# A change to a kernel

A Trainium2 kernel in raw Bass. Each change is traced through the code before it is run; then its result is given, and at the end why.

## The inputs

The reference program's inputs, by name, type and shape:

~~~text
x: float32 [625, 1024]
src: int32 [20000]
dst: int32 [20000]
edge_type_8: int32 [20000]
L0_gnn_W: float32 [1024, 1024]
L0_gnn_a: float32 [1, 2048]
L1_gnn_weight: float32 [8, 1024, 1024]
L1_gnn_root: float32 [1024, 1024]
L1_gnn_bias: float32 [1024]
L1_gnn_w_gate: float32 [2048, 1024]
L1_gnn_b_gate: float32 [1024]
~~~

## The kernel

This version passes the check below. Parts that the changes do not touch are left out, as marked.

~~~python
import concourse.bass as bass
from concourse import mybir
from contextlib import ExitStack
def gat_rgcn_kernel(nc, dst_cols, src_cols, type_cols, dst_units, xT, x, weights, a, bias, b_gate, counts_dram, out):
    f32 = mybir.dt.float32
    f32r = mybir.dt.float32r
    bf16 = mybir.dt.bfloat16
    f16 = mybir.dt.float16
    i32 = mybir.dt.int32
    i16 = mybir.dt.int16
    ALU = mybir.AluOpType
    ACT = mybir.ActivationFunctionType
    X = mybir.AxisListType.X
    ds = bass.ds
    N, D = x.shape
    P = 128
    KT = D // P
    NT = -(-N // P)
    NP = NT * P
    H2 = D // 2
    R = counts_dram.shape[0]
    EPS = 1e-5
    SLOPE = 0.1
    FLT_MAX = 3.4028234e38
    TILES = dst_cols.shape[1]
    DEPTH = 3
    PAIR = 2
    UNITS = dst_units.shape[0]
    WIN = P // R
    WINDOWS = NP // WIN
    HALF_W = WINDOWS // 2
    SUM_W = 5
    SPLIT = 320
    NE = N + N % 2
    NCOL = [(0, SPLIT), (SPLIT, NE - SPLIT)]
    RING = 4
    STEPS = R + 1
    ITEMS = 2 + 2 * KT
    GB = 3
    MEANS = 2 * KT
    def rows(t):
        return P if t < NT - 1 else N - P * (NT - 1)
    ctx = ExitStack()
    with ctx:
        def sem(name):
            return ctx.enter_context(nc.semaphore(name))
        def sb(name, shape, dt, where=ctx):
            return where.enter_context(nc.sbuf_tensor(name, shape, dt))
        M_hi = [sb("M_hi0", [P, KT, NP], f32r)]
        M_lo = [sb("M_lo0", [P, KT, NP], f32r)]
        w_raw = [sb(f"w_raw{b}", [P, H2], f32) for b in range(RING)]
        w_hi = [sb(f"w_hi{b}", [P, H2], f32r) for b in range(RING)]
        w_lo = [sb(f"w_lo{b}", [P, H2], f32r) for b in range(RING)]
        ident = sb("ident", [P, P], f32)
        ones = sb("ones", [P, P], f32)
        ones_r = sb("ones_r", [P, P], f32r)
        eps_col = sb("eps_col", [P, 1], f32)
        alr = sb("alr", [P, 2 * NT], f32)
        rowsum = sb("rowsum", [P, NT], f32)
        mv = sb("mv", [P, NT, 2], f32)
        rstd = sb("rstd", [P, NT], f32)
        stats = sb("stats", [P, 2, 2, 6], f32)
        with ExitStack() as counting:
            sb("under_M_lo1", [P, KT, NP], f32, counting)
            src_f = sb("src_f", [P, TILES], f32, counting)
            q_f = sb("q_f", [P, TILES], f32, counting)
            lohi_row = sb("lohi_row", [1, 2 * WINDOWS], i32, counting)
            win_base = sb("win_base", [P, WINDOWS], f32, counting)
            iota_node = sb("iota_node", [P, NP], f16, counting)
            zeros = sb("zeros", [P, P], bf16, counting)
            hot_src = sb("hot_src", [P, PAIR, DEPTH * NP], bf16, counting)
            hot_q = sb("hot_q", [P, PAIR, DEPTH * P], bf16, counting)
            with ExitStack() as setup:
                ints = sb("ints", [P, 3, TILES], i32, setup)
                iota_i = sb("iota_i", [P, NP], i32, setup)
                part_col = sb("part_col", [P, 1], f32, setup)
                win_edge = sb("win_edge", [P, 2], f32, setup)
                lohi = sb("lohi", [WINDOWS, 4], f32, setup)
            win_sb = [sb(f"win_sb{b}", [P, NP], f32, counting) for b in range(2)]
        M1 = sb("M1", [P, 2, KT, NP], f32r)
        M_lo.append(M1[:, 0, :, :])
        M_hi.append(M1[:, 1, :, :])
        h_parts = M1[:, :, :, :].rearrange("p s a b -> p s (a b)").rearrange("p s (l t n) -> p (s l) t n", l=2, t=NT)
        def h_part(low, half, t, p=P):
            return h_parts[0:p, ds(2 * half + low, 1), t, :].rearrange("p o n -> p (o n)")
        with ExitStack() as early:
            counts = sb("counts", [P, NT, R, NP], i16, early)
            counts_all = sb("counts_all", [P, NT, NP], f32, early)
            count_f = sb("count_f", [P, NT, SUM_W * WIN], f32, early)
            count_sum = sb("count_sum", [P, NT, SUM_W * WIN], f32, early)
            with ExitStack() as setup:
                type_f = sb("type_f", [P, TILES], f32, setup)
                units_i = sb("units_i", [UNITS, PAIR * P], i32, setup)
                unit_mm = sb("unit_mm", [UNITS, 2], f32, setup)
                unit_diag = sb("unit_diag", [UNITS, 2, UNITS + 1], f32, setup)
                iota_up = sb("iota_up", [P, UNITS], f32, setup)
                iota_down = sb("iota_down", [P, UNITS], f32, setup)
                reach = sb("reach", [WINDOWS, 2, UNITS], f32, setup)
            diag = sb("diag", [P, NT, P], f32, early)
            junk = sb("junk", [P, 2, H2], f32, early)
            dots = sb("dots", [P, 4 * NT], f32, early)
            a_bc = sb("a_bc", [P, 2 * D], f32, early)
            with ExitStack() as first:
                xT_raw = sb("xT_raw", [P, KT, N], f32, first)
            att = sb("att", [P, NT, NP], f32, early)
        with ExitStack() as late:
            x1_hi = sb("x1_hi", [P, NT, D], f32r, late)
# ... lines 108 to 114 left out
            with ExitStack() as agg:
                C_hi = sb("C_hi", [P, NT, NP], f32r, agg)
                inv = sb("inv", [P, NE], f32, agg)
                mt = [sb(f"mt{b}", [P, SPLIT], f32, agg) for b in range(4)]
                c16 = sb("c16", [P, NT, NP], i16, agg)
            with ExitStack() as final:
                xf = sb("xf", [P, NT, D], f32, final)
                zt = [sb(f"zt{b}", [P, H2], f32, final) for b in range(2)]
        ps = ctx.enter_context(nc.psum_tensor("ps", [P, 8 * H2], f32))
        def bank(b, p=P, c0=0, c=H2):
            return ps[0:p, b * H2 + c0:b * H2 + c0 + c]
        def pair(b, p=P):
            return ps[0:p, 2 * b * H2:2 * (b + 1) * H2]
        edges_here = sem("edges_here")
        xT_here = [sem(f"xT_here{k}") for k in range(KT)]
        a_here = sem("a_here")
        bias_here = sem("bias_here")
        x_here = sem("x_here")
        raw_here = [sem(f"raw_here{b}") for b in range(RING)]
        w_hi_done = sem("w_hi_done")
        w_lo_done = sem("w_lo_done")
        w_used = sem("w_used")
        pool_consts = sem("pool_consts")
        pool_step = sem("pool_step")
        dve_step = sem("dve_step")
        act_step = sem("act_step")
        consts_done = sem("consts_done")
        units_diag_done = sem("units_diag_done")
        units_bcast = sem("units_bcast")
        lohi_done = sem("lohi_done")
        lohi_turned = sem("lohi_turned")
        row_done = sem("row_done")
        built = [sem(f"built{s}") for s in range(PAIR)]
        slot_free = [sem(f"slot_free{s}") for s in range(PAIR)]
        window_counted = sem("window_counted")
        window_copied = sem("window_copied")
        turned = sem("turned")
        turned_read = sem("turned_read")
        flushed = sem("flushed")
        summed = sem("summed")
        xT_hi_done = sem("xT_hi_done")
        xT_lo_done = sem("xT_lo_done")
        u_ready = sem("u_ready")
        u_drained = sem("u_drained")
        h_hi_done = sem("h_hi_done")
        diag_done = sem("diag_done")
        ar_bcast = sem("ar_bcast")
        sum_done = sem("sum_done")
        leaky_done = sem("leaky_done")
# ... lines 164 to 201 left out
        SEG_W = 0
        SEG_U = 2
        SEG_G = SEG_U + 2 * STEPS
        SEGS = SEG_G + 4
        BANKS_G = NT * (SEG_G)
        def chunk_rows(n, k):
            if n < SEG_G:
                return (n // 2) * D + k * P, (n % 2) * H2
            m = n - SEG_G
            return (STEPS + 1 + (1 - m % 2)) * D + k * P, (m // 2) * H2
        def closes(n):
            return not isinstance(n, int) or n < SEG_G or n % 2 == 1
        def used_before(n):
            if not isinstance(n, int) or n < SEG_G:
                return n * (KT - 1)
            return SEG_G * (KT - 1) + (n - SEG_G) * KT - (n - SEG_G) // 2
        def filled(n):
            if not isinstance(n, int) or n < SEG_G:
                return n * NT + NT
            return BANKS_G + NT * ((n - SEG_G) // 2 + 1)
        def items(v):
            return [divmod(i, NT) for i in range(v * KT * NT // HALF_W, (v + 1) * KT * NT // HALF_W)]
        def chunk_ends(v):
            return [k for k, t in items(v) if t == NT - 1]
        block = ctx.enter_context(nc.Block())
        @block.sync
        def _(sp):
            def load_chunk(n, k, at=None, first=False):
                if not first:
                    sp.wait_ge(w_lo_done, 8 * n + k - RING + 1)
                r0, c0 = at or chunk_rows(n, k)
                sp.dma_start(w_raw[k % RING][:, :], weights[ds(r0, P), c0:c0 + H2]).then_inc(raw_here[k % RING], 16)
            def load_ahead(n, last=False):
                for k in range(KT):
                    if k < KT - RING:
                        load_chunk(n, k + RING)
                    elif not last:
                        load_chunk(n + 1, k + RING - KT)
            sp.dma_start(ints[:, 0, :], dst_cols).then_inc(edges_here, 16)
            sp.dma_start(ints[:, 1, :], src_cols).then_inc(edges_here, 16)
            sp.dma_start(ints[:, 2, :], type_cols).then_inc(edges_here, 16)
            sp.dma_start(units_i[:, :], dst_units).then_inc(edges_here, 16)
            for k in range(KT):
                if k < RING:
                    load_chunk(0, k, first=True)
                sp.dma_start(xT_raw[:, k, :], xT[k * P:(k + 1) * P, :]).then_inc(xT_here[k], 16)
            sp.dma_start(a_bc[:, :], a[0, :].partition_broadcast(P)).then_inc(a_here, 16)
            load_ahead(0)
            load_ahead(1)
            sp.wait_ge(turned_read, 2 * WINDOWS + 1)
            for m in range(NT):
                sp.dma_start(counts_dram[:, m, :, :].rearrange("r p n -> p r n"), counts[:, m, :, :]).then_inc(flushed, 16)
            sp.wait_ge(attT_lo_done, NT)
            sp.wait_ge(flushed, 16 * NT)
            sp.dma_start(u[:, 0:NT - 1, :], x[0:P * (NT - 1), :].rearrange("(t p) d -> p t d", p=P)).then_inc(x_here, 16)
            sp.dma_start(u[0:rows(NT - 1), NT - 1, :], x[P * (NT - 1):N, :]).then_inc(x_here, 16)
            sp.dma_start(bias_bc[:, :], bias.partition_broadcast(P)).then_inc(bias_here, 16)
            sp.dma_start(bg_bc[:, :], b_gate.partition_broadcast(P)).then_inc(bias_here, 16)
            sp.dma_start(c16[:, :, :], counts_dram[0, :, :, :].rearrange("m p n -> p m n")).then_inc(c16_here, 16)
            def step_loads(i, last):
                for h in range(2):
                    n = 2 * i + SEG_U + h
                    for k in range(KT - RING):
                        load_chunk(n, k + RING, at=((i + 1) * D + (k + RING) * P, h * H2))
                    for k in range(RING):
                        load_chunk(n + 1, k, at=((i + 1 + h) * D + k * P, (1 - h) * H2))
                if not last:
                    sp.wait_ge(C_ready, i + 1)
                    sp.dma_start(c16[:, :, :], counts_dram[ds(i + 1, 1), :, :, :].rearrange("o m p n -> p (o m) n"))\
                      .then_inc(c16_here, 16)
            with sp.Fori(0, R // 2 - 1) as j:
                for s in range(2):
                    step_loads(2 * j + s, False)
            step_loads(R - 2, False)
            step_loads(R - 1, True)
            for n in range(SEG_U + 2 * R, SEGS):
                load_ahead(n, last=n == SEGS - 1)
            for t in range(NT):
                sp.wait_ge(y2_done, t + 1)
                sp.dma_start(out[t * P:t * P + rows(t), :], u[0:rows(t), t, :]).then_inc(out_done, 16)
            sp.wait_ge(out_done, 16 * NT)
        @block.gpsimd
        def _(pool):
            steps = [0]
            def step(ins):
                steps[0] += 1
                ins.then_inc(pool_step, 1)
                pool.wait_ge(pool_step, steps[0])
            pool.sem_inc(m_lo_done, 4)
            pool.iota(iota_i[:, :], pattern=[[1, NP]], base=0, channel_multiplier=0).then_inc(pool_consts, 1)
            pool.iota(part_col[:, :], pattern=[[0, 1]], base=0, channel_multiplier=1,
                      allow_small_or_imprecise_dtypes=True).then_inc(pool_consts, 1)
            pool.iota(iota_up[:, :], pattern=[[1, UNITS]], base=1, channel_multiplier=0,
                      allow_small_or_imprecise_dtypes=True).then_inc(pool_consts, 1)
            pool.iota(iota_down[:, :], pattern=[[-1, UNITS]], base=1000, channel_multiplier=0,
                      allow_small_or_imprecise_dtypes=True).then_inc(pool_consts, 1)
            pool.iota(win_base[:, :], pattern=[[P, WINDOWS]], base=0, channel_multiplier=0,
                      allow_small_or_imprecise_dtypes=True).then_inc(pool_consts, 1)
            def split_chunk(n, k):
                pool.wait_ge(w_hi_done, 8 * n + k + 1)
                pool.tensor_tensor(w_lo[k % RING][:, :], w_raw[k % RING][:, :], w_hi[k % RING][:, :].bitcast(f32),
                                   ALU.subtract).then_inc(w_lo_done, 1)
            def split_ahead(n, last=False):
                for k in range(KT):
                    if k < KT - RING:
                        split_chunk(n, k + RING)
                    elif not last:
                        split_chunk(n + 1, k + RING - KT)
            def add_relations(half, v):
                pool.wait_ge(turned_read, 2 * (HALF_W * half + v + 1) + 1)
                cols = ds((HALF_W * half + v + 1 - SUM_W) * WIN, SUM_W * WIN)
                n = [(v + 1) // SUM_W * 2 * R - 2 * R]
                def ordered(ins):
                    n[0] += 1
                    ins.then_inc(summed, 1)
                    pool.wait_ge(summed, (HALF_W // SUM_W * 2 * R) * half + n[0])
                ordered(pool.tensor_copy(count_sum[:, :, :], counts[:, :, 0, cols]))
                for r in range(1, R):
                    ordered(pool.tensor_copy(count_f[:, :, :], counts[:, :, r, cols]))
                    ordered(pool.tensor_tensor(count_sum[:, :, :], count_sum[:, :, :], count_f[:, :, :], ALU.add))
                ordered(pool.tensor_copy(counts_all[:, :, cols], count_sum[:, :, :]))
            for k in range(KT):
                if k < RING:
                    split_chunk(0, k)
                pool.wait_ge(xT_hi_done, k + 1)
                pool.tensor_tensor(M_lo[0][:, k, 0:N], xT_raw[:, k, :], M_hi[0][:, k, 0:N].bitcast(f32),
                                   ALU.subtract).then_inc(xT_lo_done, 1)
            with pool.Fori(0, 2) as half:
                for v in range(HALF_W):
                    for k in chunk_ends(v):
                        split_chunk(half + (k + RING) // KT, (k + RING) % KT)
                    if v % SUM_W == SUM_W - 1:
                        add_relations(half, v)
            for t in range(NT):
                pool.wait_ge(x1_hi_done, t + 1)
                pool.tensor_tensor(x1_lo[0:rows(t), t, :], u[0:rows(t), t, :], x1_hi[0:rows(t), t, :].bitcast(f32),
                                   ALU.subtract).then_inc(x1_lo_done, 1)
            def means(i, odd, half):
                for e in range(half * MEANS // 2, (half + 1) * MEANS // 2):
                    c0, cn = NCOL[e % 2]
                    pool.wait_ge(m_hi_done, MEANS * i + e + 1)
                    pool.tensor_tensor(M_lo[1 - odd][:, e // 2, c0:c0 + cn], mt[e % 4][:, 0:cn],
                                       M_hi[1 - odd][:, e // 2, c0:c0 + cn].bitcast(f32), ALU.subtract)\
                        .then_inc(m_lo_done, 1)
            def step_work(i, odd):
                for half in range(2):
                    split_ahead(2 * i + SEG_U + half)
                    means(i, odd, half)
            with pool.Fori(0, R // 2) as j:
                for s in range(2):
                    step_work(2 * j + s, s)
# ... lines 353 to 355 left out
            for t in range(NT):
                r = slice(0, rows(t))
                if t == 0:
                    pool.wait_ge(g_drained, 3 + ITEMS * R)
                pool.tensor_tensor(xf[r, t, :], x1_hi[r, t, :].bitcast(f32), x1_lo[r, t, :].bitcast(f32), ALU.add)\
                    .then_inc(xf_done, 1)
            split_ahead(SEG_G + 1)
            for t in range(NT):
                r = slice(0, rows(t))
                pool.wait_ge(tanh_done, t + 1)
                pool.wait_ge(xf_done, t + 1)
                pool.tensor_tensor(u[r, t, :], u[r, t, :], xf[r, t, :], ALU.subtract).then_inc(d_done, 1)
            split_ahead(SEG_G + 2)
            split_ahead(SEG_G + 3, last=True)
        @block.scalar
        def _(act):
            act.sem_inc(window_copied, 1)
            act.sem_inc(turned_read, 1)
            def split_chunk(n, k, first=False):
                act.wait_ge(raw_here[k % RING], 32 * n + 16 * (k // RING) + 16)
                if not first:
                    m, j = (n, k - RING) if k >= RING else (n - 1, k + KT - RING)
                    if closes(m) and j == KT - 1:
                        act.wait_ge(u_ready, filled(m))
                    else:
                        act.wait_ge(w_used, used_before(m) + j + 1)
                nc.scalar.copy(w_hi[k % RING][:, :], w_raw[k % RING][:, :]).then_inc(w_hi_done, 1)
            def split_ahead(n, last=False):
                for k in range(KT):
                    if k < KT - RING:
                        split_chunk(n, k + RING)
                    elif not last:
                        split_chunk(n + 1, k + RING - KT)
# ... lines 389 to 393 left out
            def place(w, part):
                blocks = [(0, NT - 1), (NT - 1, NT)][part]
                act.wait_ge(turned, 2 * w + part + 1)
                nc.scalar.copy(counts[:, blocks[0]:blocks[1], :, ds(WIN * w, WIN)],
                               bank(7, c=(blocks[1] - blocks[0]) * P).rearrange("p (m d r) -> p m r d", d=WIN, r=R))\
                  .then_inc(turned_read, 1)
            with act.Fori(0, 2) as half:
                for v in range(HALF_W):
                    w = HALF_W * half + v
                    act.wait_ge(window_counted, w + 1)
                    nc.scalar.copy(win_sb[v % 2][:, :].rearrange("p (b n) -> p b n", b=2),
                                   ps[:, 5 * H2:7 * H2].rearrange("p (b n) -> p b n", b=2)[:, :, 0:SPLIT])\
                      .then_inc(window_copied, 1)
                    if v:
                        place(w - 1, 1)
                    place(w, 0)
                    if v == HALF_W - 1:
                        place(w, 1)
                    for k in chunk_ends(v):
                        split_chunk(half + (k + RING) // KT, (k + RING) % KT)
                for t in range(NT):
                    act.wait_ge(u_ready, NT * half + t + 1)
                    nc.scalar.copy(h_part(0, half, t, rows(t)), bank(t, rows(t))).then_inc(h_hi_done, 1)
            act.wait_ge(ar_bcast, 1)
            act.wait_ge(diag_done, 1)
            for t in range(NT):
                nc.scalar.activation(att[0:rows(t), t, :].rearrange("p (b n) -> p b n", b=2),
                                     ps[0:rows(t), 5 * H2:7 * H2].rearrange("p (b n) -> p b n", b=2)[:, :, 0:SPLIT],
                                     ACT.Identity, bias=alr[0:rows(t), t:t + 1]).then_inc(sum_done, 1)
            for t in range(NT):
# ... lines 424 to 439 left out
            def means(i, odd, half):
                for e in range(half * MEANS // 2, (half + 1) * MEANS // 2):
                    c0, cn = NCOL[e % 2]
                    act.wait_ge(g_drained, ITEMS * i + e + 2 + 3 + 1)
                    nc.scalar.copy(M_hi[1 - odd][:, e // 2, c0:c0 + cn], mt[e % 4][:, 0:cn]).then_inc(m_hi_done, 1)
            def step_work(i, odd):
                for half in range(2):
                    split_ahead(2 * i + SEG_U + half)
                    means(i, odd, half)
# ... lines 449 to 451 left out
            for half in range(2):
                split_ahead(SEG_U + 2 * R + half)
                for t, kh in [(t, kh) for t in range(NT) for kh in range(2)][half * NT:(half + 1) * NT]:
                    act.wait_ge(xt2_ready, 2 * (2 * t + kh) + 1)
                    nc.scalar.copy(M_hi[1][:, 4 * kh:4 * kh + 4, t * P:t * P + rows(t)],
                                   bank(5 + 2 * (2 * t + kh) % GB).rearrange("p (k n) -> p k n", k=4)[:, :, 0:rows(t)])\
                      .then_inc(xt2_hi_done, 1)
            split_ahead(SEG_G)
            for t in range(NT):
                for kh in range(2):
                    it = 2 * t + kh
                    act.wait_ge(uT_ready, it + 1)
                    nc.scalar.copy(M_hi[0][:, 4 * kh:4 * kh + 4, t * P:t * P + rows(t)],
                                   bank(5 + it % GB).rearrange("p (k n) -> p k n", k=4)[:, :, 0:rows(t)])\
                      .then_inc(uT_hi_done, 1)
            split_ahead(SEG_G + 1)
            for t in range(NT):
                nc.scalar.activation(u[0:rows(t), t, :], u[0:rows(t), t, :], ACT.Tanh).then_inc(tanh_done, 1)
            split_ahead(SEG_G + 2)
            split_ahead(SEG_G + 3, last=True)
            for t in range(NT):
                act.wait_ge(var_done, t + 1)
                nc.scalar.activation(rstd[0:rows(t), t:t + 1], mv[0:rows(t), t, 1:2], ACT.Sqrt,
                                     bias=eps_col[0:rows(t), :]).then_inc(std2_done, 1)
        @block.vector
        def _(dve):
            steps = [0]
            def step(ins):
                steps[0] += 1
                ins.then_inc(dve_step, 1)
                dve.wait_ge(dve_step, steps[0])
            v = nc.vector
            dve.sem_inc(u_drained, NT)
            dve.sem_inc(g_drained, 3)
            v.memset(ones[:, :], 1.0)
            v.memset(zeros[:, :], 0.0)
            v.memset(ones_r[:, :].bitcast(f32), 1.0)
            v.memset(eps_col[:, :], EPS)
            v.memset(rowsum[:, :], 1.0)
            v.memset(mv[:, :, :], 1.0)
            step(v.memset(dots[:, :], 0.0))
            dve.wait_ge(pool_consts, 5)
            step(v.tensor_copy(iota_node[:, :], iota_i[:, :]))
            step(v.tensor_scalar(ident[:, :], iota_node[:, 0:P], part_col[:, :], None, ALU.is_equal))
            v.tensor_scalar(win_edge[:, 0:1], part_col[:, :], float(WIN), None, ALU.mult)
            step(v.tensor_scalar(win_edge[:, 1:2], part_col[:, :], float(WIN), float(WIN - 1), ALU.mult, ALU.add))
            dve.wait_ge(edges_here, 64)
            v.tensor_reduce(unit_mm[:, 0:1], units_i[:, :], X, ALU.max)
            step(v.tensor_reduce(unit_mm[:, 1:2], units_i[:, :], X, ALU.min))
            for c in range(2):
                d = v.tensor_scalar(unit_diag[:, c, 0:UNITS], ident[0:UNITS, 0:UNITS], unit_mm[:, c:c + 1], None, ALU.mult)
            d.then_inc(units_diag_done, 1)
            v.tensor_copy(src_f[:, :], ints[:, 1, :])
            step(v.tensor_copy(q_f[:, :], ints[:, 0, :]))
            step(v.tensor_copy(type_f[:, :], ints[:, 2, :]))
            step(v.scalar_tensor_tensor(q_f[:, :], q_f[:, :], float(R), type_f[:, :], ALU.mult, ALU.add))
            dve.wait_ge(units_bcast, 1)
            step(v.scalar_tensor_tensor(reach[:, 0, :], ps[0:WINDOWS, 4 * H2:4 * H2 + UNITS], win_edge[0:WINDOWS, 0:1],
                                        iota_down[0:WINDOWS, :], ALU.is_ge, ALU.mult))
            step(v.scalar_tensor_tensor(reach[:, 1, :], ps[0:WINDOWS, 5 * H2:5 * H2 + UNITS], win_edge[0:WINDOWS, 1:2],
                                        iota_up[0:WINDOWS, :], ALU.is_le, ALU.mult))
            step(v.tensor_reduce(lohi[:, 0:2], reach[:, :, :], X, ALU.max))
            step(v.tensor_scalar(lohi[:, 2:3], lohi[:, 0:1], -1.0, 1000.0, ALU.mult, ALU.add))
            v.tensor_scalar(lohi[:, 3:4], lohi[:, 2:3], 1.0, lohi[:, 1:2], ALU.add, ALU.max).then_inc(lohi_done, 1)
            dve.wait_ge(lohi_turned, 1)
            v.tensor_copy(lohi_row[:, 0:WINDOWS], ps[0:1, 6 * H2:6 * H2 + WINDOWS])
            v.tensor_copy(lohi_row[:, WINDOWS:2 * WINDOWS], ps[0:1, 7 * H2:7 * H2 + WINDOWS]).then_inc(row_done, 1)
            dve.wait_ge(row_done, 1)
            turn = dve.alloc_register("dve_turn")
            dve.reg_mov(turn, 0)
            with dve.Fori(0, 2) as half:
                for v_ in range(HALF_W):
                    w = HALF_W * half + v_
                    lo = dve.value_load(lohi_row[0:1, ds(w, 1)], min_val=0, max_val=UNITS - 1)
                    hi = dve.value_load(lohi_row[0:1, ds(w + WINDOWS, 1)], min_val=1, max_val=UNITS)
                    with dve.Fori(lo, hi) as unit:
                        dve.reg_add(turn, turn, 1)
                        n = dve.snap(turn, min_val=1, max_val=WINDOWS * UNITS)
                        for s in range(PAIR):
                            col = ds(unit * PAIR + s, 1)
                            dve.wait_ge(slot_free[s], n)
                            v.tensor_scalar(hot_src[:, s, ds((n % DEPTH) * NP, NP)], iota_node[:, :], src_f[:, col], None, ALU.is_equal)
                            v.tensor_scalar(hot_q[:, s, ds((n % DEPTH) * P, P)], iota_node[:, 0:P], win_base[:, ds(w, 1)], q_f[:, col],
                                            ALU.add, ALU.is_equal).then_inc(built[s], 1)
                for t in range(NT):
                    r = slice(0, rows(t))
                    dve.wait_ge(h_hi_done, NT * half + t + 1)
                    if t == 0:
                        dve.wait_ge(a_here, 16)
                    for lr in range(2):
                        v.scalar_tensor_tensor(junk[r, lr, :], bank(t, rows(t)), 1.0, a_bc[r, ds(half * H2 + lr * D, H2)],
                                               ALU.mult, ALU.mult, accum_out=dots[r, ds(half * 2 * NT + lr * NT + t, 1)])
                    v.tensor_tensor(h_part(1, half, t, rows(t)), bank(t, rows(t)), h_part(0, half, t, rows(t)).bitcast(f32),
                                    ALU.subtract).then_inc(u_drained, 1)
                    dve.wait_ge(u_drained, NT * half + t + 1 + NT)
            step(v.tensor_tensor(alr[:, :], dots[:, 0:2 * NT], dots[:, 2 * NT:4 * NT], ALU.add))
            for t in range(NT):
                d = v.tensor_scalar(diag[:, t, :], ident[:, :], alr[:, NT + t:NT + t + 1], None, ALU.mult)
            d.then_inc(diag_done, 1)
            for t in range(NT):
                r = slice(0, rows(t))
                dve.wait_ge(sum_done, t + 1)
                v.scalar_tensor_tensor(att[r, t, :], att[r, t, :], SLOPE, att[r, t, :], ALU.mult, ALU.max)\
                    .then_inc(leaky_done, 1)
            dve.wait_ge(summed, 2 * HALF_W // SUM_W * 2 * R)
            for t in range(NT):
                r = slice(0, rows(t))
# ... lines 559 to 561 left out
            dve.wait_ge(att_done, NT)
            step(v.tensor_scalar(rowsum[:, :], rowsum[:, :], EPS, None, ALU.add))
            step(v.reciprocal(rowsum[:, :], rowsum[:, :]))
            for t in range(NT):
# ... lines 566 to 570 left out
            def elu_start(t):
                r = slice(0, rows(t))
                dve.wait_ge(hp_ready, t + 1)
                v.tensor_scalar(et[t % 2][r, :], pair(t % 3, rows(t)), rowsum[r, t:t + 1], 0.0, ALU.mult, ALU.min)\
                    .then_inc(elu_in, 1)
                v.tensor_scalar(gt[t % 2][r, :], pair(t % 3, rows(t)), rowsum[r, t:t + 1], 0.0, ALU.mult, ALU.max)\
                    .then_inc(hp_read, 1)
            def elu_end(t):
                r = slice(0, rows(t))
                dve.wait_ge(elu_exp, t + 1)
                dve.wait_ge(hp_read, t + 1)
                step(v.scalar_tensor_tensor(gt[t % 2][r, :], et[t % 2][r, :], -1.0, gt[t % 2][r, :], ALU.add, ALU.add))
                step(v.tensor_tensor(u[r, t, :], gt[t % 2][r, :], u[r, t, :], ALU.add))
                for c in range(2):
                    s_ = v.bn_stats(stats[r, t % 2, c, :], u[r, t, c * H2:(c + 1) * H2])
                step(s_)
                v.bn_aggr(mv[r, t, :], stats[r, t % 2, :, :]).then_inc(y_done, 1)
# ... lines 588 to 609 left out
            def convert_counts(i):
                dve.wait_ge(c16_here, 16 * i + 16)
                v.tensor_copy(C_hi[:, :, :], c16[:, :, :]).then_inc(C_ready, 1)
            def add_u(i, half, t):
                r = slice(0, rows(t))
                dve.wait_ge(u_ready, 2 * NT * i + NT * (SEG_U + half) + t + 1)
                v.tensor_tensor(u[r, t, half * H2:(half + 1) * H2], bank(t, rows(t)), u[r, t, half * H2:(half + 1) * H2],
                                ALU.add).then_inc(u_drained, 1)
            def invert(i, q):
                c0, cn = NCOL[q]
                dve.wait_ge(g_ready, ITEMS * i + q + 1)
                v.tensor_scalar(inv[:, c0:c0 + cn], bank(5 + q, c=cn), 1.0, None, ALU.max).then_inc(g_drained, 1)
                dve.wait_ge(g_drained, ITEMS * i + 3 + q + 1)
                v.reciprocal(inv[:, c0:c0 + cn], inv[:, c0:c0 + cn]).then_inc(inv_ready, 1)
            def scale_mean(i, e):
                q = e + 2
                c0, cn = NCOL[e % 2]
                if e == 0:
                    dve.wait_ge(inv_ready, 2 * i + 2)
                dve.wait_ge(g_ready, ITEMS * i + q + 1)
                dve.wait_ge(m_lo_done, MEANS * i + e + 1)
                v.tensor_tensor(mt[e % 4][:, 0:cn], bank(5 + q % GB, c=cn), inv[:, c0:c0 + cn], ALU.mult)\
                    .then_inc(g_drained, 1)
            def step_work(i):
                convert_counts(i)
                for half in range(2):
                    add_u(i, half, 0)
                    if half == 0:
                        invert(i, 0)
                        invert(i, 1)
                    for n in range(MEANS // 2):
                        scale_mean(i, half * MEANS // 2 + n)
                        if n < NT - 1:
                            add_u(i, half, n + 1)
# ... lines 644 to 646 left out
            for half in range(2):
                for t in range(NT):
                    add_u(R, half, t)
                for t, kh in [(t, kh) for t in range(NT) for kh in range(2)][half * NT:(half + 1) * NT]:
                    it = 2 * (2 * t + kh) + 1
                    dve.wait_ge(xt2_ready, it + 1)
                    v.tensor_copy(M_lo[1][:, 4 * kh:4 * kh + 4, t * P:t * P + rows(t)],
                                  bank(5 + it % GB).rearrange("p (k n) -> p k n", k=4)[:, :, 0:rows(t)])\
                        .then_inc(xt2_lo_done, 1)
            for t in range(NT):
                for kh in range(2):
                    it = 2 * t + kh
                    dve.wait_ge(uT_hi_done, it + 1)
                    v.tensor_tensor(M_lo[0][:, 4 * kh:4 * kh + 4, t * P:t * P + rows(t)],
                                    bank(5 + it % GB).rearrange("p (k n) -> p k n", k=4)[:, :, 0:rows(t)],
                                    M_hi[0][:, 4 * kh:4 * kh + 4, t * P:t * P + rows(t)].bitcast(f32), ALU.subtract)\
                        .then_inc(uT_lo_done, 1)
            for half in range(2):
                for t in range(NT):
                    r, c = slice(0, rows(t)), slice(half * H2, (half + 1) * H2)
                    z = zt[t % 2]
                    dve.wait_ge(u_ready, BANKS_G + NT * half + t + 1)
                    v.tensor_tensor(z[r, :], bank(t, rows(t)), bg_bc[r, c], ALU.add).then_inc(u_drained, 1)
                    dve.wait_ge(u_drained, BANKS_G + NT * half + t + 1 + NT)
                    dve.wait_ge(d_done, t + 1)
                    step(v.tensor_tensor(z[r, :], z[r, :], u[r, t, c], ALU.mult))
                    step(v.scalar_tensor_tensor(u[r, t, c], xf[r, t, c], 2.0, z[r, :], ALU.mult, ALU.add))
                    if half:
                        for hh in range(2):
                            s_ = v.bn_stats(stats[r, t % 2, hh, :], u[r, t, hh * H2:(hh + 1) * H2])
                        step(s_)
                        v.bn_aggr(mv[r, t, :], stats[r, t % 2, :, :]).then_inc(var_done, 1)
            for t in range(NT):
                r = slice(0, rows(t))
                dve.wait_ge(std2_done, t + 1)
                step(v.reciprocal(rstd[r, t:t + 1], rstd[r, t:t + 1]))
                v.tensor_scalar(u[r, t, :], u[r, t, :], mv[r, t, 0:1], rstd[r, t:t + 1], ALU.subtract, ALU.mult)\
                    .then_inc(y2_done, 1)
        @block.tensor
        def _(pe):
            mm = nc.tensor.matmul
            for s in range(PAIR):
                pe.sem_inc(slot_free[s], DEPTH)
            pe.wait_ge(units_diag_done, 1)
            for c in range(2):
                last = mm(ps[0:WINDOWS, (4 + c) * H2:(4 + c) * H2 + UNITS], ones[0:UNITS, 0:WINDOWS],
                          unit_diag[:, c, 0:UNITS], start=True, stop=True)
            last.then_inc(units_bcast, 1)
            pe.wait_ge(lohi_done, 1)
            for c in range(2):
                last = mm(ps[0:1, (6 + c) * H2:(6 + c) * H2 + WINDOWS], lohi[:, 2 + c:3 + c],
                          ident[0:WINDOWS, 0:WINDOWS], start=True, stop=True)
            last.then_inc(lohi_turned, 1)
            pe.wait_ge(row_done, 1)
            turn = pe.alloc_register("pe_turn")
            pe.reg_mov(turn, 0)
            def product_item(k, t, lhs_hi, lhs_lo, opens, closes_):
                c = slice(t * P, t * P + rows(t))
                o = bank(t, rows(t))
                mm(o, lhs_hi[:, k, c], w_hi[k % RING][:, :], start=opens, stop=False)
                mm(o, lhs_lo[:, k, c], w_hi[k % RING][:, :], start=False, stop=False)
                last = mm(o, lhs_hi[:, k, c], w_lo[k % RING][:, :], start=False, stop=closes_)
                if closes_:
                    last.then_inc(u_ready, 1)
                elif t == NT - 1:
                    last.then_inc(w_used, 1)
            def turn_back(w, v, part):
                pe.wait_ge(turned_read, 2 * w + part + 1)
                if part == 0:
                    pe.wait_ge(window_copied, w + 2)
                for j, m in enumerate(range(NT - 1) if part == 0 else [NT - 1]):
                    last = nc.tensor.transpose(bank(7, c0=j * P, c=P), win_sb[v % 2][:, m * P:(m + 1) * P], ident[:, :])
                last.then_inc(turned, 1)
            with pe.Fori(0, 2) as half:
                for v in range(HALF_W):
                    w = HALF_W * half + v
                    lo = pe.value_load(lohi_row[0:1, ds(w, 1)], min_val=0, max_val=UNITS - 1)
                    hi = pe.value_load(lohi_row[0:1, ds(w + WINDOWS, 1)], min_val=1, max_val=UNITS)
                    pe.wait_ge(window_copied, w + 1)
                    for c in range(2):
                        mm(bank(5 + c, c=2), zeros[:, :], zeros[:, 0:2], start=True, stop=False, skip_group_check=True)
                    with pe.Fori(lo, hi) as unit:
                        pe.reg_add(turn, turn, 1)
                        n = pe.snap(turn, min_val=1, max_val=WINDOWS * UNITS)
                        for s in range(PAIR):
                            pe.wait_ge(built[s], n)
                            for c in range(2):
                                last = mm(bank(5 + c, c=SPLIT), hot_q[:, s, ds((n % DEPTH) * P, P)],
                                          hot_src[:, s, ds((n % DEPTH) * NP + c * SPLIT, SPLIT)],
                                          start=False, stop=False, skip_group_check=True)
                            last.then_inc(slot_free[s], 1)
                    for c in range(2):
                        last = mm(bank(5 + c, c=2), zeros[:, :], zeros[:, 0:2], start=False, stop=True,
                                  skip_group_check=True)
                    last.then_inc(window_counted, 1)
                    if v:
                        turn_back(w - 1, v - 1, 1)
                    for k, t in items(v):
                        if t == 0:
                            pe.wait_ge(w_lo_done, 8 * half + k + 1)
                            pe.wait_ge(xT_lo_done, k + 1)
                        if k == 0:
                            pe.wait_ge(u_drained, NT * half + t + 1)
                        product_item(k, t, M_hi[0], M_lo[0], k == 0, k == KT - 1)
                    turn_back(w, v, 0)
                    if v == HALF_W - 1:
                        turn_back(w, v, 1)
            def product(n, lhs_hi, lhs_lo, before, open_=True, close=True):
                for k in range(KT):
                    pe.wait_ge(w_lo_done, 8 * n + k + 1)
                    for t in range(NT):
                        if k == 0 and open_ and before is not None:
                            pe.wait_ge(u_drained, before + t + 1)
                        product_item(k, t, lhs_hi, lhs_lo, open_ and k == 0, close and k == KT - 1)
            pe.wait_ge(turned_read, 2 * WINDOWS + 1)
            pe.wait_ge(diag_done, 1)
            for c in range(2):
                last = mm(bank(5 + c, c=SPLIT), ones[:, :], diag[:, :, :].rearrange("p a b -> p (a b)")[:, c * SPLIT:(c + 1) * SPLIT],
                          start=True, stop=True)
            last.then_inc(ar_bcast, 1)
# ... lines 767 to 775 left out
            for t in range(NT):
# ... lines 777 to 779 left out
                for half in range(2):
                    o = bank(2 * (t % 3) + half, rows(t))
                    for d in range(NT):
                        k = slice(0, rows(d))
                        mm(o, M_hi[0][k, d, c], h_parts[k, 2 * half, d, :], start=d == 0, stop=False)
                        mm(o, M_lo[0][k, d, c], h_parts[k, 2 * half, d, :], start=False, stop=False)
                        last = mm(o, M_hi[0][k, d, c], h_parts[k, 2 * half + 1, d, :], start=False, stop=d == NT - 1)
                last.then_inc(hp_ready, 1)
            for t in range(NT):
# ... lines 789 to 796 left out
            def aggregate(i, half):
                if half == 0:
                    pe.wait_ge(C_ready, i + 1)
                for q in range(0 if half == 0 else 2 + MEANS // 2, 2 + (half + 1) * MEANS // 2):
                    c0, cn = NCOL[q % 2]
                    o = bank(5 + q % GB, c=cn)
                    pe.wait_ge(g_drained, ITEMS * i + q + 1)
                    for m in range(NT):
                        if q < 2:
                            last = mm(o, ones_r[:, :], C_hi[:, m, c0:c0 + cn], start=m == 0, stop=m == NT - 1)
                        else:
                            r, f = slice(0, rows(m)), slice((q - 2) // 2 * P, (q - 2) // 2 * P + P)
                            mm(o, x1_hi[r, m, f], C_hi[r, m, c0:c0 + cn], start=m == 0, stop=False)
                            last = mm(o, x1_lo[r, m, f], C_hi[r, m, c0:c0 + cn], start=False, stop=m == NT - 1)
                    last.then_inc(g_ready, 1)
            def step_work(i, odd):
                for half in range(2):
                    n = 2 * i + SEG_U + half
                    product(n, M_hi[odd], M_lo[odd], 2 * NT * i + NT * (SEG_U + half))
                    aggregate(i, half)
                pe.wait_ge(m_lo_done, MEANS * i + MEANS + 4)
# ... lines 818 to 853 left out
def kernel(**inputs):
# ... lines 855 to 864 left out
    def padded(v, fill):
        row = np.full((tiles * 128,), fill, np.int32)
        row[:edges] = v
        return row
# ... lines 869 to 884 left out
    args = [nc.dram_tensor(name, v.shape, mybir.dt.from_np(v.dtype), kind="ExternalInput").ap() for name, v in arrays.items()]
    counts = nc.dram_tensor("counts_dram", (relations, -(-n // 128), 128, 128 * -(-n // 128)), mybir.dt.int16, kind="Internal").ap()
    out = nc.dram_tensor("out", (n, d), mybir.dt.float32, kind="ExternalOutput").ap()
# ... lines 888 to 890 left out
~~~

## The check

Each version is built for the chip and then run in the instruction-level simulator with its race detector on. The run must end, and the outputs must be finite and agree with the reference within bounds. A version can fail by a data race, a semaphore race, a deadlock, NaN or inf, wrong values, a read of memory that it has not written, or a refusal by the build. The simulator fills memory that was never written with NaN and refuses most reads of bytes that still belong to an earlier tile.

## Change 1, to the kernel above

~~~diff
--- before.py
+++ after.py
@@ -25,6 +25,7 @@
     TILES = dst_cols.shape[1]
     DEPTH = 3
     PAIR = 2
+    HOT = PAIR * (NP + P)
     UNITS = dst_units.shape[0]
     WIN = P // R
     WINDOWS = NP // WIN
@@ -65,11 +66,10 @@
             src_f = sb("src_f", [P, TILES], f32, counting)
             q_f = sb("q_f", [P, TILES], f32, counting)
             lohi_row = sb("lohi_row", [1, 2 * WINDOWS], i32, counting)
-            win_base = sb("win_base", [P, WINDOWS], f32, counting)
+            iota_q = sb("iota_q", [P, P], f32, counting)
             iota_node = sb("iota_node", [P, NP], f16, counting)
             zeros = sb("zeros", [P, P], bf16, counting)
-            hot_src = sb("hot_src", [P, PAIR, DEPTH * NP], bf16, counting)
-            hot_q = sb("hot_q", [P, PAIR, DEPTH * P], bf16, counting)
+            hot = sb("hot", [P, DEPTH * HOT], bf16, counting)
             with ExitStack() as setup:
                 ints = sb("ints", [P, 3, TILES], i32, setup)
                 iota_i = sb("iota_i", [P, NP], i32, setup)
@@ -144,8 +144,8 @@
         lohi_done = sem("lohi_done")
         lohi_turned = sem("lohi_turned")
         row_done = sem("row_done")
-        built = [sem(f"built{s}") for s in range(PAIR)]
-        slot_free = [sem(f"slot_free{s}") for s in range(PAIR)]
+        built = sem("built")
+        slot_free = sem("slot_free")
         window_counted = sem("window_counted")
         window_copied = sem("window_copied")
         turned = sem("turned")
@@ -223,6 +223,11 @@
             return [divmod(i, NT) for i in range(v * KT * NT // HALF_W, (v + 1) * KT * NT // HALF_W)]
         def chunk_ends(v):
             return [k for k, t in items(v) if t == NT - 1]
+        PE_ENGINE, DVE_ENGINE = mybir.EngineType.PE, mybir.EngineType.DVE
+        def window_range(engine, w):
+            why = "a count of units of the edge list, worked out above"
+            return [nc.values_load(lohi_row[0:1, ds(w + c * WINDOWS, 1)], engines=(engine,), min_val=c, max_val=UNITS - 1 + c,
+                                   skip_runtime_bounds_check_because=why) for c in range(2)]
         block = ctx.enter_context(nc.Block())
         @block.sync
         def _(sp):
@@ -295,7 +300,7 @@
                       allow_small_or_imprecise_dtypes=True).then_inc(pool_consts, 1)
             pool.iota(iota_down[:, :], pattern=[[-1, UNITS]], base=1000, channel_multiplier=0,
                       allow_small_or_imprecise_dtypes=True).then_inc(pool_consts, 1)
-            pool.iota(win_base[:, :], pattern=[[P, WINDOWS]], base=0, channel_multiplier=0,
+            pool.iota(iota_q[:, :], pattern=[[1, P]], base=0, channel_multiplier=0,
                       allow_small_or_imprecise_dtypes=True).then_inc(pool_consts, 1)
             def split_chunk(n, k):
                 pool.wait_ge(w_hi_done, 8 * n + k + 1)
@@ -482,6 +487,7 @@
                 dve.wait_ge(dve_step, steps[0])
             v = nc.vector
             dve.sem_inc(u_drained, NT)
+            dve.sem_inc(built, PAIR - 1)
             dve.sem_inc(g_drained, 3)
             v.memset(ones[:, :], 1.0)
             v.memset(zeros[:, :], 0.0)
@@ -522,17 +528,19 @@
             with dve.Fori(0, 2) as half:
                 for v_ in range(HALF_W):
                     w = HALF_W * half + v_
-                    lo = dve.value_load(lohi_row[0:1, ds(w, 1)], min_val=0, max_val=UNITS - 1)
-                    hi = dve.value_load(lohi_row[0:1, ds(w + WINDOWS, 1)], min_val=1, max_val=UNITS)
+                    lo, hi = window_range(DVE_ENGINE, w)
                     with dve.Fori(lo, hi) as unit:
                         dve.reg_add(turn, turn, 1)
                         n = dve.snap(turn, min_val=1, max_val=WINDOWS * UNITS)
+                        at = dve.snap((n % DEPTH) * HOT)
+                        tile = dve.snap(unit * PAIR)
+                        dve.wait_ge(slot_free, n)
                         for s in range(PAIR):
-                            col = ds(unit * PAIR + s, 1)
-                            dve.wait_ge(slot_free[s], n)
-                            v.tensor_scalar(hot_src[:, s, ds((n % DEPTH) * NP, NP)], iota_node[:, :], src_f[:, col], None, ALU.is_equal)
-                            v.tensor_scalar(hot_q[:, s, ds((n % DEPTH) * P, P)], iota_node[:, 0:P], win_base[:, ds(w, 1)], q_f[:, col],
-                                            ALU.add, ALU.is_equal).then_inc(built[s], 1)
+                            v.tensor_scalar(hot[:, ds(at + s * NP, NP)], iota_node[:, :], src_f[:, ds(tile + s, 1)], None,
+                                            ALU.is_equal)
+                            v.tensor_scalar(hot[:, ds(at + PAIR * NP + s * P, P)], iota_q[:, :], float(P * v_),
+                                            q_f[:, ds(tile + s, 1)], ALU.add, ALU.is_equal).then_inc(built, 1)
+                v.tensor_scalar(iota_q[:, :], iota_q[:, :], float(P * HALF_W), None, ALU.add)
                 for t in range(NT):
                     r = slice(0, rows(t))
                     dve.wait_ge(h_hi_done, NT * half + t + 1)
@@ -685,8 +693,7 @@
         @block.tensor
         def _(pe):
             mm = nc.tensor.matmul
-            for s in range(PAIR):
-                pe.sem_inc(slot_free[s], DEPTH)
+            pe.sem_inc(slot_free, DEPTH)
             pe.wait_ge(units_diag_done, 1)
             for c in range(2):
                 last = mm(ps[0:WINDOWS, (4 + c) * H2:(4 + c) * H2 + UNITS], ones[0:UNITS, 0:WINDOWS],
@@ -720,21 +727,21 @@
             with pe.Fori(0, 2) as half:
                 for v in range(HALF_W):
                     w = HALF_W * half + v
-                    lo = pe.value_load(lohi_row[0:1, ds(w, 1)], min_val=0, max_val=UNITS - 1)
-                    hi = pe.value_load(lohi_row[0:1, ds(w + WINDOWS, 1)], min_val=1, max_val=UNITS)
+                    lo, hi = window_range(PE_ENGINE, w)
                     pe.wait_ge(window_copied, w + 1)
                     for c in range(2):
                         mm(bank(5 + c, c=2), zeros[:, :], zeros[:, 0:2], start=True, stop=False, skip_group_check=True)
                     with pe.Fori(lo, hi) as unit:
                         pe.reg_add(turn, turn, 1)
                         n = pe.snap(turn, min_val=1, max_val=WINDOWS * UNITS)
+                        at = pe.snap((n % DEPTH) * HOT)
                         for s in range(PAIR):
-                            pe.wait_ge(built[s], n)
+                            pe.wait_ge(built, n * PAIR + s)
                             for c in range(2):
-                                last = mm(bank(5 + c, c=SPLIT), hot_q[:, s, ds((n % DEPTH) * P, P)],
-                                          hot_src[:, s, ds((n % DEPTH) * NP + c * SPLIT, SPLIT)],
+                                last = mm(bank(5 + c, c=SPLIT), hot[:, ds(at + PAIR * NP + s * P, P)],
+                                          hot[:, ds(at + s * NP + c * SPLIT, SPLIT)],
                                           start=False, stop=False, skip_group_check=True)
-                            last.then_inc(slot_free[s], 1)
+                        last.then_inc(slot_free, 1)
                     for c in range(2):
                         last = mm(bank(5 + c, c=2), zeros[:, :], zeros[:, 0:2], start=False, stop=True,
                                   skip_group_check=True)
~~~

### Trace

1. The diff, hunk by hunk.
   - `HOT = PAIR * (NP + P)`: a new constant.
   - `win_base` [P, WINDOWS] f32 becomes `iota_q` [P, P] f32. `hot_src` and `hot_q` merge into `hot` [P, DEPTH * HOT] bf16. All are in the `counting` scope.
   - `built` and `slot_free` become one semaphore each instead of PAIR.
   - `window_range` replaces `value_load` with `nc.values_load` on `lohi_row`.
   - Pool: the fifth iota writes `iota_q` as 0..127.
   - Vector start: `dve.sem_inc(built, PAIR - 1)`.
   - Vector unit loop: one `slot_free` wait per unit, new offsets, an immediate `float(P * v_)`. After the windows of each half, `iota_q` is updated in place.
   - Tensor: one initial `slot_free` increment of DEPTH, new `built` thresholds, new offsets, one `slot_free` increment per unit.

2. Offsets in `hot`. The split 320 + (NE - 320) and the attention view over two 320-column halves go with NP = 640, NT = 5. HOT = 2 * 768 = 1536 elements. For slot 0, the source blocks are at 0 and 640 and the destination blocks at 1280 and 1408, ending at 1536. Slot 2 starts at 3072 and ends at 4608 = DEPTH * HOT. The old buffers held 3840 + 768 = 4608 elements, so the bytes match. The tensor engine reads `at + PAIR * NP + s * P` and `at + s * NP + c * SPLIT`, the same addresses the vector engine writes. No block overlaps another.

3. Does `slot_free` still protect a slot? It starts at 3. The vector engine waits for n before unit n. Units 1, 2 and 3 pass at once into slots 1, 2, 0. Unit 4 reuses slot 1 and needs 4, which is reached when unit 1's last matmul completes. That increment now sits on s = 1, c = 1. The Trainium skill's TensorE page states that matmuls start and complete in program order, so this one increment covers all four matmuls of the unit. The protection holds.

4. Does `built` count right? It starts at 1. Unit 1: the s = 0 destination block brings 2, and the tensor engine waits for 1 * 2 + 0 = 2. The s = 1 block brings 3, and the wait is for 3. Unit 10 takes it from 19 to 20, then 21; the waits are 20 and 21. The source block precedes the destination block on the strictly FIFO vector queue, as before. All increments come from one engine, with the initial one ahead of them. No deadlock or ambiguous wait follows.

5. Values. The old test was iota + P * w equal to `q_f`. The new one is `iota_q` + P * v_, with `iota_q` raised by P * HALF_W after half 0. For half 1, v_ = 0 the sum starts at P * HALF_W = P * w. All are small integers exact in f32. The immediate and the pointer scalar are both f32, and `q_f` is f32. Values agree, provided the second half reads the raised `iota_q`.

6. Is the raised `iota_q` visible in half 1? Between the update and those reads, the vector engine runs five drain instructions and waits `dve.wait_ge(u_drained, NT * half + t + 1 + NT)` on each. Those later increments come after the update on a FIFO queue, so the read-after-write is separated. The update itself follows the last reads of `iota_q` on the same queue and touches the same elements in place. Nothing damaging appears in half 0.

7. Space. `iota_q` takes 512 bytes where `win_base` took 4 * WINDOWS. The buffers in `counting` after the placeholder are 8 * TILES (`src_f`, `q_f`), 8 * WINDOWS (`lohi_row`), 512, 1280, 256, 9216, and 5120 for `win_sb`. UNITS and WINDOWS are partition counts, at most 128 each, so with TILES at most 256 the sum is at most 2048 + 1024 + 512 + 1280 + 256 + 9216 + 5120 = 19456. The second half of `M1` is KT * NP * 4 bytes: with KT = 8 (H2 is one bank of 512 floats, so D = 1024) that is 20480. The region still ends inside `M1`.

8. That sum raises a question: `M1` reuses the `counting` space, so who writes it, and when? `under_M_lo1` reserves KT * NP * 4 bytes for the first half of `M1`. The second half, `M1[:, 1, ...]`, lies over `src_f`, `q_f`, `lohi_row`, `iota_q`, `iota_node`, `zeros` and `hot`. `h_part(low, half, t)` picks row 2 * half + low of a view with two rows per half of `M1`. With half = 1, low = 0 it is the first 10240 bytes of that second half, 2048 bytes per t. `iota_q` starts at about 8 * TILES + 8 * WINDOWS, at most 3072, and ends by 3584. It lies under `h_part(0, 1, t)` for some t in 0 or 1, both with 128 rows.

9. What orders the scalar engine's write there? It runs `act.wait_ge(u_ready, NT * half + t + 1)` and then `nc.scalar.copy(h_part(0, half, t, rows(t)), bank(t, rows(t)))`. `u_ready` comes from the tensor engine's closing product in the last window, after it has waited for the last `built`. Before the change that chain sufficed: the vector engine's last access to the counting buffers was the instruction carrying the last `built` increment.

10. Now the in-place update is inside `dve.Fori(0, 2)`, so it runs in half 1 as well, where its result is useless. It comes after the last `built` increment and carries no increment itself. The vector engine's next signal is `u_drained`, after waiting for `h_hi_done`, which the scalar engine raises only after the copy in question. The other waits of the scalar engine in half 1 (`window_counted`, `turned`, `raw_here`, `w_used`) reach back to the tensor engine or loads, whose only later link to the vector engine is again `built` or half 0's `u_drained`. So the update's read and write of `iota_q` and the scalar copy into the same bytes are unordered. If the copy lands first, the update adds P * HALF_W to 128 columns of h.

11. Remaining places. `lohi_row` is read by both engines after `row_done`, and each engine's last loads precede its own last window's builds or matmuls, so the overlay does not reach them. The range bounds 0..UNITS - 1 and 1..UNITS are unchanged. The internals of `nc.values_load` are not printed.

12. Weighing. The rebuilt semaphores and offsets hold. The unordered pair in step 10 is present on every schedule as a missing edge: vector update of `iota_q` in half 1 against the scalar copy into `h_part(0, 1, t)`. In practice the update probably finishes early, so wrong values are less likely than a report by the race detector. The forecast is a data race in SBUF.

Verdict before the run: it fails with a data race (chance of passing: 8 in 100).

### Result

The version failed with a data race.

~~~text
RaceCondition: Single-core race (core 0)
WRITE(M1) without proper synchronization with prior op WRITE(iota_q) which is DVE instruction #515, but this WRITE is only synchronized with DVE instructions through #514.
Prior Instruction I-4445 : DVE TensorScalarPtr out=[dt.float32@iota_q_set:[[128, 128], [1, 128]]] in=[dt.float32@iota_q_set:[[128, 128], [1, 128]], 2560] op0=AluOpType.add reverse0=False op1=AluOpType.bypass reverse1=False apply_transpose=False is_tensor_scalar_addr=False is_scalar_tensor_tensor=False is_tensor_tensor_scan=False negate_second_output=False 
Current Instruction I-2233 : ACT TensorCopy out=[dt.float32r@M1_set:R[Activation_tmp_2240][[10240, 128], [1, 512]]] in=[dt.float32@ps_set:[[4096, 128], [1, 512]]]  update:S[h_hi_done]++1
~~~

## Trying a fix

Step 10 found it. `DVE instruction #515` (I-4445) is the second-half update of `iota_q`, adding 2560 = P * HALF_W. I-2233 is the scalar copy into `M1`, incrementing `h_hi_done`. The repair tried here is to signal the update and make that copy wait for it.

~~~diff
--- before.py
+++ after.py
@@ -147,4 +147,5 @@
         built = sem("built")
         slot_free = sem("slot_free")
+        iota_moved = sem("iota_moved")
         window_counted = sem("window_counted")
         window_copied = sem("window_copied")
@@ -417,4 +418,5 @@
                     for k in chunk_ends(v):
                         split_chunk(half + (k + RING) // KT, (k + RING) % KT)
+                act.wait_ge(iota_moved, half + 1)
                 for t in range(NT):
                     act.wait_ge(u_ready, NT * half + t + 1)
@@ -541,5 +543,5 @@
                             v.tensor_scalar(hot[:, ds(at + PAIR * NP + s * P, P)], iota_q[:, :], float(P * v_),
                                             q_f[:, ds(tile + s, 1)], ALU.add, ALU.is_equal).then_inc(built, 1)
-                v.tensor_scalar(iota_q[:, :], iota_q[:, :], float(P * HALF_W), None, ALU.add)
+                v.tensor_scalar(iota_q[:, :], iota_q[:, :], float(P * HALF_W), None, ALU.add).then_inc(iota_moved, 1)
                 for t in range(NT):
                     r = slice(0, rows(t))
~~~

The scalar copies of each half now follow the update of that half, so `iota_q` is finished before `M1` takes its bytes. The update waits for no scalar copy of its own half, so no cycle arises. `iota_moved` rises once per half, and its second increment follows the first half's wait through `h_hi_done`. One more semaphore is used and no space. The remaining risk is a fault elsewhere that this race hid. Chance of passing: 91 in 100.

The patched version passed the check.

The run confirms that the missing edge was the only fault the check saw; the patched version was not run on a chip. The patch cures the fault: `iota_moved` carries the order that `built` no longer gave. It also makes the half 0 copies wait, although they write the first half of `M1`, so it gives up that overlap with the update. The useless half 1 update stays.

## Why change 1 failed

When another engine writes memory that a later tensor reuses, it must first wait for a signal that the last access to the old tensor carries, or that is ordered behind that access. The printed allocation scopes and waits decide this. In the original kernel the last vector access to these bytes carried, or preceded, the last `built` increment, from which the scalar engine's waits descend.

The Trainium skill's architecture page calls unsynchronised access to one memory a real hazard. A late update would corrupt h, but much tensor and scalar work separates the two, so actual harm on a chip is unclear (not run).

The trace in hindsight. Step 10 decided it, and the patched version, which adds the edge that the step found missing, passed.

Step 9 proves false in one detail, which leaves the verdict standing. The 4608 elements of `hot`, the 19456-byte sum, the 20480-byte half of `M1` and the `built` thresholds recount correctly.

Step 9 put the closing products in the last window. The message prints the added constant P * HALF_W as 2560, so HALF_W is 20 and each window takes two of the 40 items. The five closers are items 35 to 39 and fall in windows 17, 18 and 19 of the half, so only those for t = 3 and t = 4 are in the last window. For the other three, the scalar engine's own waits on `turned` in the last window, which precede its copies, supply the chain back to the last `built`.

The runs showed no second fault.

To carry over. When an access is added to a buffer whose bytes a later tensor reuses, check on every trip of the loop, the last included, that the engine that reuses them waits for a signal that the access carries or that is ordered behind it.
